# A change to a kernel

A Trainium2 kernel in raw Bass for eight cores. Each change is traced through the code before it is run; then its result is given, and at the end why.

## The inputs

From the reference program:

~~~python
kernel_name = 'mk_macaron_d1_jaxref_r8_2299a0'
~~~

The reference program's inputs, by name, type and shape, before any split over the cores:

~~~text
L0_attn_x: float32 [4, 1024, 128]
L0_attn_Wq: float32 [128, 128]
L0_attn_bq: float32 [128]
L0_attn_Wk: float32 [128, 128]
L0_attn_bk: float32 [128]
L0_attn_Wv: float32 [128, 128]
L0_attn_bv: float32 [128]
L0_attn_Wo: float32 [128, 128]
L0_attn_bo: float32 [128]
L0_ffn_Wg: float32 [128, 8]
L0_ffn_bg: float32 [8]
L0_ffn_W1: float32 [8, 128, 512]
L0_ffn_b1: float32 [8, 512]
L0_ffn_W2: float32 [8, 512, 128]
L0_ffn_b2: float32 [8, 128]
~~~

## The kernel

This version passes the check below. Parts that the changes do not touch are left out, as marked.

~~~python
from contextlib import ExitStack
import numpy as np
import concourse.bass as bass
import concourse.mybir as mybir
F32 = mybir.dt.float32
F32R = mybir.dt.float32r
U32 = mybir.dt.uint32
ALU = mybir.AluOpType
ACT = mybir.ActivationFunctionType
AX = mybir.AxisListType
P = 128
D = 128
B, S = 4, 1024
CORES = 8
CORES_PER_SEQ = CORES // B
OWN = S // CORES_PER_SEQ
TILES = S // P
EPS = 1e-5
E = 8
F = 512
HC = F // P
CH = 512
CT = CH // P
W_RING = 4
# ... lines 25 to 31 stand in the diff
BUSY_LOGITS = 2, 3
BUSY_TAIL = 4
BUSY = {("turn_xn",): 6, ("turn_max",): 1}
BUSY |= {("max", 1, n): 1 if n < 4 else 2 for n in range(8)}
BUSY_EARLY, BUSY_SCORES = 4, 4
BUSY_DEN = 13
OWN_FIRST = 1
UNIT = 2
LAG = 2
H, DH = 16, 8
HG = 4
G = H // HG
SLOT = P // HG
ROWS = SLOT // DH
# ... lines 46 to 48 left out
QT = OWN // P
# ... lines 50 to 60 left out
def wait(eng, sem, n):
    if n > 0:
        eng.wait_ge(sem, n)
# ... lines 64 to 76 left out
    def sem(self, name):
        return self.ctx.enter_context(self.nc.semaphore(f"{self.tag}_{name}"))
class Kept:
    def __init__(self, nc, ctx):
        k = Scope(nc, ctx, "kept")
        self.x_all = k.sb("x_all", [P, TILES * D])
        self.cst = k.sb("cst", [P, C_END])
        self.ident = self.cst[:, C_ID:C_ID + P]
        self.half_power = k.sb("half_power", [P, CT])
        self.w_hi = k.sb("w_hi", [P, E, 2 * F], F32R)
        self.w_lo = k.sb("w_lo", [P, E, 2 * F], F32R)
# ... lines 88 to 93 left out
        self.xn_t = self.turned[:, 0:2, :]
        halves = self.turned[:, :, :].rearrange("p (n a) (b s) -> p n (a b) s", n=2, b=2)
        self.xn_keys, self.own_keys = halves[:, 0], halves[:, 1]
        self.region = k.sb("region", [P, W_RING * 2 * F])
        self.raw = [self.region[:, 0:OWN], self.region[:, OWN:OWN + S]]
        self.xn_others = self.region[:, 3 * F:4 * F]
        self.att_w_raw = self.region[:, (W_RING // 2) * 2 * F:][:, 0:MATS * D].rearrange("p (m d) -> p m d", m=MATS)
        self.att_w = [k.sb(f"att_w_{p}", [P, MATS, D], F32R) for p in ("hi", "lo")]
        self.wo = k.sb("wo", [P, G, D])
        self.b_qk = k.sb("b_qk", [P, MATS])
        self.b_v = k.sb("b_v", [P, 1])
        self.wo_flat = k.sb("wo_flat", [P, D])
        self.b_o = k.sb("b_o", [P, D])
        self.rope = k.sb("rope", [P, 2, S])
        self.xn = k.sb("xn", [P, QT, D])
        self.att_stats = k.sb("att_stats", [P, QT, 6])
        self.att_mean_var = k.sb("att_mean_var", [P, QT, 2])
        self.att_var_eps = k.sb("att_var_eps", [P, QT])
        self.att_rstd = k.sb("att_rstd", [P, QT])
# ... lines 113 to 117 left out
        self.neg_max_part = k.sb("neg_max_part", [P, 2, QT, HG])
# ... lines 119 to 121 left out
        self.var_ready = k.sem("var_ready")
        self.rstd_ready = k.sem("rstd_ready")
        self.xn_ready = k.sem("xn_ready")
        self.xhi_ready = k.sem("xhi_ready")
        self.xlo_ready = k.sem("xlo_ready")
# ... lines 127 to 134 left out
def part(h):
    return slice(h * OWN, (h + 1) * OWN)
def att_statistics(dve, kept, h):
    base = 2 * QT * h
    for t in range(QT):
        at = slice(h * OWN + t * P, h * OWN + (t + 1) * P)
        dve.bn_stats(kept.att_stats[:, t, :], kept.x_all[:, at]).then_inc(kept.ln_step, 1)
    dve.wait_ge(kept.ln_step, base + QT)
    for t in range(QT):
        dve.bn_aggr(kept.att_mean_var[:, t, :], kept.att_stats[:, t, :]).then_inc(kept.ln_step, 1)
    dve.wait_ge(kept.ln_step, base + 2 * QT)
    dve.tensor_scalar(kept.att_var_eps[:, :], kept.att_mean_var[:, :, 1], EPS, None, ALU.add).then_inc(kept.var_ready, 1)
def att_root(pool, kept, h):
    pool.wait_ge(kept.var_ready, h + 1)
    pool.tensor_tensor(kept.att_rstd[:, :], kept.att_var_eps[:, :], kept.half_power[:, :], ALU.pow).then_inc(kept.rstd_ready, 1)
def att_normalise(dve, kept, h):
    dve.wait_ge(kept.rstd_ready, h + 1)
    for t in range(QT):
        at = slice(h * OWN + t * P, h * OWN + (t + 1) * P)
        dve.tensor_scalar(kept.xn[:, t, :], kept.x_all[:, at], kept.att_mean_var[:, t, 0:1],
                          kept.att_rstd[:, t:t + 1], ALU.subtract, ALU.mult).then_inc(kept.xn_ready, 1)
def project(pe, kept, out, m, h):
    if h == 1:
        return pe.matmul(out, kept.att_w_raw[:, m, :], kept.xn_others, start=True, stop=True)
    return three_pass(pe, out, [w[:, m, :] for w in kept.att_w], [kept.xn_t[:, p, part(h)] for p in range(2)], True, True)
def rotate(dve, kept, m, h, made, swapped, filled, read):
    a, b = kept.xn[:, :, :].rearrange("p t d -> p (t d)"), kept.raw[m][:, part(h)]
# ... lines 162 to 168 stand in the diff
    dve.tensor_tensor(high, a, b, ALU.add).then_inc(kept.high_ready[m], 1)
    dve.wait_ge(kept.high_ready[m], h + 1)
# ... lines 171 to 176 stand in the diff
def slot_rows(kept, n):
    return kept.cst[:, C_SLOT:C_SLOT + HG].unsqueeze(2).to_broadcast([P, HG, n])
def fill_spread(pool, kept):
    pool.memset(kept.spread[:, :].bitcast(F32), 0.0).then_inc(kept.spread_filled, 1)
    pool.wait_ge(kept.spread_filled, 1)
    out = kept.spread[:, ROWS:].rearrange("p (j c) -> p j c", j=HG)[:, :, 0:SLOT:ROWS]
    pool.tensor_copy(out, kept.ident[:, 0:HG * DH].rearrange("p (j d) -> p j d", j=HG)).then_inc(kept.spread_filled, 1)
def spread(kept, j, r):
    return kept.spread[:, j * P + ROWS - r:(j + 1) * P + ROWS - r]
def place_queries(sp, kept, out, g, done):
    rows = slice(g * P // ROWS, (g + 1) * P // ROWS)
    for r, p in enumerate((kept.high, kept.high, kept.low)):
        sp.dma_start(out[r::ROWS, :].bitcast(F32), p[QUERY][rows, :].bitcast(F32)).then_inc(done, 16)
def place_keys(sp, kept, out, g, j, h, done, low_waited=None):
    rows = slice((g * HG + j) * DH, (g * HG + j + 1) * DH)
    for r, p in ((0, kept.high), (2, kept.high), (1, kept.low)):
        if p is kept.low and low_waited is not None:
            sp.wait_ge(*low_waited)
        sp.dma_start(out[j * SLOT + r:(j + 1) * SLOT:ROWS, j, :].bitcast(F32),
                     p[KEY][rows, part(h)].bitcast(F32)).then_inc(done, 16)
def ffn_phase(nc, tag, kept, n_tokens, ffn, first, c_dram, out_dram):
    NCH = n_tokens // CH
    LAST = NCH * E - 1
    x_all, ident, w_hi, w_lo, xn_t = kept.x_all, kept.ident, kept.w_hi, kept.w_lo, kept.xn_t
    iota = kept.cst[:, C_IOTA:C_IOTA + CT * E].rearrange("p (t e) -> p t e", e=E)
    with ExitStack() as ctx:
        ph = Scope(nc, ctx, tag)
        if first:
            w_raw = kept.region[:, :].rearrange("p (r f) -> p r f", r=W_RING)
            b_rows = ph.sb("b_rows", [BIASES, P])
        h = ph.sb("h", [P, H_RING, HC, CH])
        h_hi = ph.sb("h_hi", [P, 2, HC, CH], F32R)
        h_lo = ph.sb("h_lo", [P, 2, HC, CH], F32R)
        y_part = ph.sb("y_part", [P, 2, CH])
        y_sum = ph.sb("y_sum", [P, NCH, CH])
        stats = ph.sb("stats", [P, CT, 6])
        mean_var = ph.sb("mean_var", [P, CT, 2])
        var_eps = ph.sb("var_eps", [P, CT])
        rstd = ph.sb("rstd", [P, CT])
        xn = kept.xn
        xn_whole = ph.sb("xn_whole", [P, CH])
# ... lines 218 to 229 left out
        numerator = ph.sb("numerator", [P, CT, E])
        comb = ph.sb("comb", [P, CT, E])
        last_weight = ph.sb("last_weight", [P, CT])
        c_rows = ph.sb("c_rows", [E, CH])
        c_wide = ph.sb("c_wide", [P, C_RING, CH])
        h_ps = ph.psum("h_ps", [P, HC, CH])
        y_ps = ph.psum("y_ps", [P, 2, CH])
        t_ps = ph.psum("t_ps", [P, CH])
        g_bank = ph.psum("g_bank", [P, CH])
        y_last = y_part[:, LAST % 2, :]
        def last_ps(t):
            return h_ps[:, t, 0:P]
        def own_pair(n):
            return h_ps[:, 2 * n:2 * n + 2, :]
# ... lines 244 to 250 stand in the diff
        w_high = ph.sem("w_high")
        w_high_act = ph.sem("w_high_act")
        w_split = ph.sem("w_split")
        dve_step = ph.sem("dve_step")
        var_ready = ph.sem("var_ready")
        rstd_ready = ph.sem("rstd_ready")
        xn_ready = ph.sem("xn_ready")
        t_filled = ph.sem("t_filled")
        t_drained = ph.sem("t_drained")
        xhi_ready = ph.sem("xhi_ready")
        xlo_ready = ph.sem("xlo_ready")
        g_filled = ph.sem("g_filled")
        shift_ready = ph.sem("shift_ready")
        logit_read = ph.sem("logit_read")
        exp_ready = ph.sem("exp_ready")
        comb_ready = ph.sem("comb_ready")
        h_filled = ph.sem("h_filled")
        gelu_done = ph.sem("gelu_done")
        c_stored = ph.sem("c_stored")
        c_copied = [ph.sem(f"c_copied{s}") for s in range(C_RING)]
        y_taken = ph.sem("y_taken")
        y_turned = ph.sem("y_turned")
        sums_added = ph.sem("sums_added")
        half_ready = ph.sem("half_ready")
        hi_ready = ph.sem("hi_ready")
        lo_ready = ph.sem("lo_ready")
        w2_done = ph.sem("w2_done")
        y_scaled = ph.sem("y_scaled")
        y_added = ph.sem("y_added")
# ... lines 280 to 285 stand in the diff
            swapped_filled = ph.sem("swapped_filled")
            bias_filled = ph.sem("bias_filled")
            bias_added = ph.sem("bias_added")
            own_max_filled = ph.sem("own_max_filled")
            own_max_read = ph.sem("own_max_read")
        LOADS = 4
        FILLED = 4 * first
        t_uses = [("xn", -1)] + [("gate", -1)] * (not first)
        for k in range(NCH):
            more = k + 1 < NCH
            t_uses += [("xn", k)] * more + [("gate", k)] * more + [("y", k)] * more
        t_uses += [("att_xn", NCH), ("att_key", NCH), ("att_query", NCH)] * first + [("y", NCH - 1)]
        def t_use(what, k):
            return t_uses.index((what, k))
        UNITS = HC // UNIT
        def unit(n):
            return slice(n * UNIT, (n + 1) * UNIT)
# ... lines 303 to 313 stand in the diff
            def store_rows(k):
                if first and k == 0:
                    sp.wait_ge(gate_taken, 1)
                else:
                    sp.wait_ge(t_drained, t_use("gate", k - 1) + 1)
                sp.dma_start(c_dram[k], c_rows[:, :]).then_inc(c_stored, 16)
                sp.wait_ge(c_stored, 16 * (k + 1))
            def widen(i):
                k, e = divmod(i, E)
                if i >= C_RING:
# ... lines 324 to 346 stand in the diff
                            widen(i)
                sp.dma_start(kept.b_qk[:, :], ffn["b_qk"]).then_inc(kept.att_loaded, 16)
                sp.dma_start(kept.rope[:, :, :], ffn["rope"].rearrange("p (m s) -> p m s", m=2)).then_inc(kept.att_loaded, 16)
                sp.dma_start(kept.b_v[:, :], ffn["b_v"].rearrange("(d o) -> d o", o=1)).then_inc(kept.att_loaded, 16)
                sp.dma_start(kept.wo_flat[:, :], ffn["Wo"]).then_inc(kept.att_loaded, 16)
# ... lines 352 to 358 stand in the diff
                        store_rows(i // E)
                    widen(i)
                sp.wait_ge(kept.first_filled, 2)
                sp.wait_ge(kept.low_ready[KEY], 1)
                for j in range(HG):
                    if j == 1:
                        sp.wait_ge(kept.low_ready[QUERY], 1)
                        place_queries(sp, kept, kept.first_query, 0, kept.query_placed[0])
                    place_keys(sp, kept, kept.own_keys, 0, j, 0, kept.own_placed[j])
            else:
                store_rows(0)
# ... lines 370 to 376 stand in the diff
        def _(pool):
            if first:
                pool.memset(kept.wo[:, :, :], 0.0).then_inc(filled, 1)
                pool.memset(kept.half_power[:, :], -0.5).then_inc(filled, 1)
                pool.memset(kept.e_base[:, :, :], float(np.e)).then_inc(filled, 1)
                pool.memset(kept.ones_row[:, :], 1.0).then_inc(filled, 1)
# ... lines 383 to 390 stand in the diff
            root(0)
            if first:
                pool.wait_ge(constants_loaded, 16)
                fill_spread(pool, kept)
            exponential(0)
            for k in range(1, NCH):
                root(k)
                exponential(k)
            if first:
                att_root(pool, kept, 0)
        @block.vector
        def _(dve):
            steps = [0]
            def step(ins):
                ins.then_inc(dve_step, 1)
                steps[0] += 1
# ... lines 407 to 422 stand in the diff
                dve.wait_ge(xhi_ready, k + 1)
                dve.wait_ge(t_drained, t_use("xn", k - 1) + 1)
                dve.tensor_tensor(xn_t[:, 1, tokens(k)], xn_whole[:, :], xn_t[:, 0, tokens(k)].bitcast(F32),
                                  ALU.subtract).then_inc(xlo_ready, 1)
            def wide(ap, n=E):
                return ap.unsqueeze(2).to_broadcast([P, CT, n])
            def gate_shift(k):
                dve.wait_ge(g_filled, k + 1)
                for t in range(CT):
                    step(dve.max(top[:, t, :], g_ps[:, t, :]))
                settled()
                dve.tensor_tensor(shifted[:, :, 0:E], g_ps[:, :, :], wide(top[:, :, 0]), ALU.subtract).then_inc(shift_ready, 1)
                dve.tensor_tensor(shifted[:, :, E], top[:, :, 1], top[:, :, 0], ALU.subtract).then_inc(shift_ready, 1)
            def gate_places(k):
                for t in range(CT):
                    step(dve.max_index(top_at[:, t, :], top[:, t, :], g_ps[:, t, :]))
                settled()
                dve.tensor_copy(top_atf[:, :, :], top_at[:, :, 0:2]).then_inc(logit_read, 1)
                dve.wait_ge(logit_read, k + 1)
                step(dve.tensor_tensor(hit[:, :, :, :], iota.unsqueeze(2).to_broadcast([P, CT, 2, E]),
                                       top_atf[:, :, :].unsqueeze(3).to_broadcast([P, CT, 2, E]), ALU.is_equal))
            def gate_weights(k):
                dve.wait_ge(exp_ready, k + 1)
                settled()
                step(dve.tensor_reduce(e_sum[:, :], e_logit[:, :, 0:E], AX.X, ALU.add))
                step(dve.tensor_scalar(e_two[:, :], e_logit[:, :, E], 1.0, None, ALU.add))
                step(dve.tensor_tensor(second_part[:, :, :], hit[:, :, 1, :], wide(e_logit[:, :, E]), ALU.mult))
                settled()
                step(dve.scalar_tensor_tensor(denominator[:, :], e_sum[:, :], 1e-8, e_two[:, :], ALU.mult, ALU.add))
                step(dve.tensor_tensor(numerator[:, :, :], hit[:, :, 0, :], second_part[:, :, :], ALU.add))
                settled()
                step(dve.reciprocal(reciprocal[:, :], denominator[:, :]))
                settled()
# ... lines 456 to 460 left out
            def scale_result(i):
# ... lines 462 to 465 left out
                dve.scalar_tensor_tensor(out, y_ps[:, i % 2, :], kept.b_col[:, E * HC + e:E * HC + e + 1],
                                         c_wide[:, i % C_RING, :], ALU.add, ALU.mult).then_inc(y_scaled, 1)
            def sum_result(i):
                k, e = divmod(i, E)
                if e == 0:
                    return
                dve.wait_ge(y_scaled, i + 1)
                wait(dve, y_added, added(i - 1))
                dve.tensor_tensor(y_sum[:, k, :], y_sum[:, k, :], y_part[:, i % 2, :], ALU.add).then_inc(y_added, 1)
            def hidden_low(i, n):
                dve.wait_ge(hi_ready, UNITS * i + (n + 1))
                wait(dve, w2_done, i - 1)
                c = unit(n)
                dve.tensor_tensor(h_lo[:, i % 2, c], h[:, i % H_RING, c], h_hi[:, i % 2, c].bitcast(F32),
                                  ALU.subtract).then_inc(lo_ready, 1)
            def add_result(k):
# ... lines 482 to 513 stand in the diff
                for e in range(E):
                    i = k * E + e
                    if i > LAG:
                        scale_result(i - LAG - 1)
                    if not first_chunk and e == LAG:
                        sum_result(i - LAG - 1)
                    if first and last and e == 5:
                        dve.wait_ge(kept.xhi_ready, 1)
                        dve.tensor_tensor(xn_t[:, 1, part(0)], t_ps[:, :], xn_t[:, 0, part(0)].bitcast(F32),
                                          ALU.subtract).then_inc(t_drained, 1)
                    if not last and e == 0:
                        if first:
                            dve.wait_ge(x_rest, 16)
                        layernorm_stats(k + 1)
                    if not last and e == 1:
                        layernorm_apply(k + 1)
# ... lines 530 to 541 left out
                    if not first_chunk and e == 2:
                        add_result(k - 1)
                        if first and last:
                            dve.wait_ge(t_drained, t_use("y", k - 1) + 1)
                            att_statistics(dve, kept, 0)
                    if first and last and e == 3:
                        att_normalise(dve, kept, 0)
                        dve.wait_ge(bias_filled, 1)
                        dve.tensor_tensor(kept.b_o[:, :], kept.b_o[:, :], g_bank[:, 0:D], ALU.add).then_inc(bias_added, 1)
                    if first and last and e in (5, 6):
                        m, what = ((KEY, "att_key"), (QUERY, "att_query"))[e - 5]
                        n = t_use(what, NCH) + 1
# ... lines 554 to 560 left out
                    if first and first_chunk and e + SPLIT_AHEAD < E:
                        split(e + SPLIT_AHEAD)
                    if first and first_chunk and e + SPLIT_AHEAD == E:
                        dve.tensor_copy(kept.own_keys, slot_rows(kept, OWN)).then_inc(kept.first_filled, 1)
                        last_rows = ident.rearrange("p (j d r) -> p j d r", j=HG, r=ROWS)[:, :, :, ROWS - 1]
                        dve.tensor_reduce(kept.max_rows[:, :], last_rows, AX.X, ALU.add).then_inc(kept.max_rows_filled, 1)
# ... lines 567 to 586 left out
            def add_tiles():
                k = NCH - 1
                dve.wait_ge(t_filled, t_use("y", k) + 1)
                dve.tensor_tensor(x_all[:, tokens(k)], x_all[:, tokens(k)], t_ps[:, :], ALU.add).then_inc(sums_added, 1)
                dve.wait_ge(sums_added, 1)
                dve.wait_ge(half_ready, 1)
                for t in range(CT):
                    at = slice(k * CH + t * P, k * CH + (t + 1) * P)
                    dve.wait_ge(y_turned, t + 1)
                    ins = dve.scalar_tensor_tensor(x_all[:, at], last_ps(t), last_weight[:, t:t + 1], x_all[:, at], ALU.mult, ALU.add)
# ... lines 597 to 600 left out
        def _(act):
            def transposed_high(k, n):
                act.wait_ge(t_filled, n + 1)
                act.activation(xn_t[:, 0, tokens(k)], t_ps[:, :], ACT.Copy).then_inc(xhi_ready, 1)
                wait(act, xlo_ready, k)
# ... lines 606 to 615 left out
            def gelu(k, e, n):
                i = k * E + e
                if i >= H_RING:
                    act.wait_ge(lo_ready, UNITS * (i - H_RING) + n + 1)
                for c in range(n * UNIT, (n + 1) * UNIT):
                    act.wait_ge(h_filled, first + HC * i + (c + 1))
                    act.activation(h[:, i % H_RING, c, :], h_ps[:, c, :], ACT.Gelu_apprx_tanh,
                                   bias=kept.b_col[:, e * HC + c:e * HC + c + 1]).then_inc(gelu_done, 1)
            def hidden_high(i, n):
                act.wait_ge(gelu_done, HC * i + (n + 1) * UNIT)
                wait(act, w2_done, i - 1)
                act.activation(h_hi[:, i % 2, unit(n)], h[:, i % H_RING, unit(n)], ACT.Copy).then_inc(hi_ready, 1)
            def weights_high(e):
                act.wait_ge(w_loaded[e % W_RING], 32)
# ... lines 630 to 644 stand in the diff
                    i = k * E + e
                    if not last and e == 3:
# ... lines 647 to 652 stand in the diff
                        if i > 0:
                            hidden_high(i - 1, n)
                        if first_chunk and (e, n) == (GATE_AT + 1, int(first)):
                            gate_out(0, t_use("gate", -1) if not first else None)
                        if not last and (e, n) == (E - 1, UNITS - 1):
                            gate_out(k + 1, t_use("gate", k))
            bodies(body)
            for n in range(UNITS):
                hidden_high(LAST, n)
            act.wait_ge(w2_done, LAST + 1)
            act.wait_ge(y_added, added(LAST - 2))
            for t in range(CT):
                at = slice(t * P, (t + 1) * P)
                act.activation(y_last[:, at], y_ps[:, LAST % 2, at], ACT.Identity,
                               bias=kept.b_col[:, E * HC + E - 1:E * HC + E]).then_inc(y_taken, 1)
        @block.tensor
        def _(pe):
# ... lines 670 to 674 left out
            def turn_xn(k, n):
                def tile(t):
                    pe.wait_ge(xn_ready, CT * k + t + 1)
                    return pe.transpose(t_ps[:, t * P:(t + 1) * P], xn[:, t, :], ident)
                turn(n, tile)
            def logit_bias(k):
                wait(pe, logit_read, k)
                pe.matmul(g_ps[:, :, :], kept.ones_row[:, :], kept.bg_row[:, :].unsqueeze(1).to_broadcast([1, CT, E]),
                          start=True, stop=False)
            def logits(k, n):
                pe.wait_ge(t_drained, n + 1)
                for t in range(CT):
                    ins = pe.matmul(g_ps[:, t, :], xn_whole[:, t * P:(t + 1) * P], kept.wg[:, :], start=False, stop=t == CT - 1)
                ins.then_inc(g_filled, 1)
# ... lines 689 to 695 left out
                turn(n, lambda t: pe.transpose(t_ps[0:E, t * P:(t + 1) * P], comb[:, t, :], ident))
            def turn_result(k):
                pe.wait_ge(y_added, added(k * E + E - 1 - (k == NCH - 1)))
                turn(t_use("y", k), lambda t: pe.transpose(t_ps[:, t * P:(t + 1) * P], y_sum[:, k, t * P:(t + 1) * P], ident))
            def first_product(k, e):
                i = k * E + e
                def block(c, passes):
                    at = slice(c * P, (c + 1) * P)
                    return three_pass(pe, h_ps[:, c, :], [w_hi[:, e, at], w_lo[:, e, at]],
                                      [xn_t[:, p, tokens(k)] for p in range(2)], True, True, passes)
                if i == 0:
                    if first:
                        pe.wait_ge(w_high, 1)
                    pe.wait_ge(xhi_ready, 1)
# ... lines 710 to 734 stand in the diff
            def second_product(i):
                e = i % E
                wait(pe, y_scaled, i - 1)
                for c in range(HC):
                    if c % UNIT == 0:
                        pe.wait_ge(lo_ready, UNITS * i + c // UNIT + 1)
                    at = slice(F + c * P, F + (c + 1) * P)
                    ins = three_pass(pe, y_ps[:, i % 2, :], [w_hi[:, e, at], w_lo[:, e, at]],
                                     [h_hi[:, i % 2, c, :], h_lo[:, i % 2, c, :]], c == 0, c == HC - 1)
                ins.then_inc(w2_done, 1)
            if first:
                pe.wait_ge(filled, FILLED)
                keep_busy(pe, h_ps[:, 0, :], kept.wo[:, 0, :], kept.wo[:, :, :].rearrange("p t c -> p (t c)"), BUSY_FFN[0])
                pe.wait_ge(constants_loaded, 16)
                turn_xn(0, t_use("xn", -1))
                keep_busy(pe, h_ps[:, 0, :], kept.wo[:, 0, :], kept.wo[:, :, :].rearrange("p t c -> p (t c)"), BUSY_LOGITS[0])
            else:
                logit_bias(0)
                keep_busy(pe, h_ps[:, HC - 1, :], kept.w_hi[:, 0, 0:P], kept.w_hi[:, 0, 0:CH], BUSY_FFN[1])
                turn_xn(0, t_use("xn", -1))
                keep_busy(pe, h_ps[:, 0, :], kept.w_hi[:, 0, 0:P], kept.w_hi[:, 0, 0:CH], BUSY_LOGITS[1])
            def body(k, first_chunk, last):
# ... lines 757 to 763 stand in the diff
                    if not last and e == E - 1:
                        turn_gate(k + 1, t_use("gate", k))
                    if not first_chunk and e == LAG:
                        turn_result(k - 1)
                    if first and last and e == 4:
                        pe.wait_ge(kept.xn_ready, QT)
                        turn(t_use("att_xn", NCH), lambda t: pe.transpose(t_ps[:, t * P:(t + 1) * P], kept.xn[:, t, :], ident))
                    if first and last and e == 2:
                        pe.wait_ge(kept.att_loaded, 16 * ATT_LOADS)
                        pe.wait_ge(logit_read, NCH)
                        pe.matmul(g_bank[:, 0:D], kept.b_v[:, :].to_broadcast([P, P]), kept.wo_flat[:, :], start=True,
                                  stop=True).then_inc(bias_filled, 1)
                    if first and last and e in (5, 6):
                        m, what = ((KEY, "att_key"), (QUERY, "att_query"))[e - 5]
                        pe.wait_ge(kept.att_w_split, 2)
                        pe.wait_ge(bias_added, 1)
                        pe.wait_ge(t_drained, t_use(what, NCH))
# ... lines 781 to 784 left out
                    if not first and e == GATE_AT + 1:
                        turn_gate(0, t_use("gate", -1))
# ... lines 787 to 793 left out
                    if not last and e == 2:
                        turn_xn(k + 1, t_use("xn", k))
                    if not last and e == 3:
                        logit_bias(k + 1)
                        logits(k + 1, t_use("xn", k))
            def own_maximum(n):
                if n == 0:
                    pe.wait_ge(kept.query_placed[0], 16 * PARTS)
                    pe.wait_ge(gelu_done, HC * NCH * E)
                    pe.wait_ge(kept.own_placed[0], 16 * PARTS)
                for q in (2 * n, 2 * n + 1):
                    ins = pe.matmul(h_ps[:, q, :], kept.first_query[:, q * P:(q + 1) * P], kept.own_keys[:, 0, :],
# ... lines 806 to 819 left out
            if first:
                keep_busy(pe, y_ps[:, 0, :], kept.w_hi[:, 0, 0:P], kept.w_hi[:, 0, 0:CH], BUSY_TAIL)
def attention_phase(nc, tag, kept):
    x_all, ident = kept.x_all, kept.ident
    with ExitStack() as ctx:
        ph = Scope(nc, ctx, tag)
# ... lines 826 to 834 left out
        neg_max = ph.sb("neg_max", [P, QT, HG])
        max_cols = ph.sb("max_cols", [P, QT, P])
# ... lines 837 to 847 left out
        filled = ph.sem("filled")
# ... lines 849 to 870 left out
        UNITS = HG * QT * 2
# ... lines 872 to 874 left out
        def unit(u):
            j, rest = divmod(u, 2 * QT)
            return j, rest // 2, rest % 2
        PAIRS_OF_MAX = HG * QT // 2
# ... lines 879 to 889 left out
        def start_count(u):
            if u == ("values",):
                return readers["values"]
            return sum(readers.get(v[0], 1) for v in start[:start.index(u) + 1] if start_slot[v] == start_slot[u])
# ... lines 894 to 927 left out
        def out_tile(s, q):
            return ring_ps[:, q, 0:D] if s == G - 1 else ring_ps[:, RING - 1, q * D:(q + 1) * D]
        block = ctx.enter_context(nc.Block())
        @block.sync
        def _(sp):
# ... lines 933 to 937 left out
            for j in range(HG):
                rows = slice((HG + j) * DH, (HG + j + 1) * DH)
                for r, p in enumerate((kept.high, kept.low, kept.high)):
                    sp.dma_start(both[j * SLOT + r:(j + 1) * SLOT:ROWS, :, j, :].bitcast(F32),
                                 p[KEY][rows, :].bitcast(F32).rearrange("p (h s) -> p h s", h=2)).then_inc(key_placed[j], 16)
# ... lines 943 to 962 left out
        def _(pool):
            pool.memset(query[1][:, :].bitcast(F32), 0.0).then_inc(query_filled, 1)
            att_root(pool, kept, 1)
            pool.wait_ge(kept.xn_ready, 2 * QT)
            for h in range(2):
                at = slice(h * QT, (h + 1) * QT)
                pool.memset(value[:, at, :, :], 0.0).then_inc(value_filled, 1)
                pool.wait_ge(value_filled, 2 * h + 1)
                pool.memset(value[:, at, :, SUM_ROW:SUM_ROW + 1], 1.0).then_inc(value_filled, 1)
            pool.memset(max_cols[:, :, :], 0.0).then_inc(filled, 1)
# ... lines 973 to 983 left out
            x = x_all[:, part(0)].rearrange("p (t d) -> p t d", d=D)
            pool.tensor_tensor(x, x, kept.b_o[:, :].unsqueeze(1).to_broadcast([P, QT, D]), ALU.add).then_inc(bo_added, 1)
# ... lines 986 to 989 left out
        def _(dve):
            def start_maximum(h, n):
                u = ("max", h, n)
                j, q = divmod(2 * n, QT)
# ... lines 994 to 1011 left out
            def queries_with_max(t, bank, drained):
                dve.tensor_tensor(query_max[:, t % 2, :], query[t % 2][:, :].bitcast(F32), bank, ALU.add).then_inc(drained, 1)
# ... lines 1014 to 1044 left out
            dve.wait_ge(filled, 1)
# ... lines 1046 to 1053 left out
            def add_output(bank, done):
                dve.wait_ge(bo_added, 1)
                dve.tensor_tensor(x_all[:, part(0)], x_all[:, part(0)], bank, ALU.add).then_inc(done, 1)
# ... lines 1057 to 1077 left out
            tiles = [slice(q * P, (q + 1) * P) for q in range(QT)]
            for at in tiles:
                dve.tensor_tensor(head_sum[:, s % 2, at], o_ps[:, at], den_back[:, at], ALU.mult).then_inc(head_scaled, 1)
            dve.wait_ge(out_added, 1)
            for q, at in enumerate(tiles):
                dve.wait_ge(out_done, q + 2)
                dve.tensor_tensor(x_all[:, at], x_all[:, at], out_tile(s, q), ALU.add).then_inc(out_added, 1)
        @block.scalar
        def _(act):
# ... lines 1087 to 1098 left out
            def take_values(h):
# ... lines 1100 to 1102 left out
                act.activation(value[:, h * QT:(h + 1) * QT, :, 0::ROWS],
                               start_banks(u)[:, h, :].rearrange("p (t h d) -> p t h d", t=QT, h=H), ACT.Copy).then_inc(start_drained(u), 1)
# ... lines 1105 to 1113 left out
            for g in range(G):
                for p in range(POS):
# ... lines 1116 to 1122 left out
                    else:
                        heads = slice(pair * PAIR, (pair + 1) * PAIR)
# ... lines 1125 to 1130 left out
        def _(pe):
            def busy(out, n):
                keep_busy(pe, out, kept.w_hi[:, 0, 0:P], kept.w_hi[:, 0, 0:OWN], n)
            def make(u):
# ... lines 1135 to 1137 left out
                if u[0] == "turn_xn":
                    pe.wait_ge(kept.xn_ready, 2 * QT)
                    for t in range(QT):
                        ins = pe.transpose(first[:, t * P:(t + 1) * P], kept.xn[:, t, :], ident)
# ... lines 1142 to 1145 left out
                elif u[0] == "place":
# ... lines 1147 to 1149 left out
                    for j in heads:
                        for r in (0, 2):
                            pe.matmul((first, second)[j % 2], spread(kept, j, r), kept.high[KEY][:, part(1)], start=r == 0, stop=False)
                    pe.wait_ge(kept.low_ready[KEY], 2)
                    for j in heads:
                        ins = pe.matmul((first, second)[j % 2], spread(kept, j, 1), kept.low[KEY][:, part(1)], start=False, stop=True)
                elif u[0] == "max":
                    j, q = divmod(2 * u[2], QT)
# ... lines 1158 to 1165 left out
                elif u[0] == "turn_max":
                    pe.wait_ge(max_ready, 1)
                    for q in range(QT):
                        ins = pe.transpose(first[:, q * P:(q + 1) * P], max_cols[:, q, :], ident)
                ins.then_inc(pro_filled, 1)
            def value_tile(n):
                h, t = divmod(n, QT)
                u = ("values",)
                out = start_banks(("values",))[:, h, t * D:(t + 1) * D]
                at = slice(n * P, (n + 1) * P)
                if h == 1:
                    ins = pe.matmul(out, kept.xn_others[:, t * P:(t + 1) * P], kept.att_w_raw[:, VALUE, :], start=True, stop=True)
                else:
                    ins = three_pass(pe, out, [kept.xn_t[:, p, at] for p in range(2)], [w[:, VALUE, :] for w in kept.att_w], True, True)
                if t == QT - 1:
# ... lines 1181 to 1191 left out
            def turn_max(t):
# ... lines 1193 to 1195 left out
                for q in range(QT):
# ... lines 1197 to 1204 left out
            def score(g, p, n):
# ... lines 1206 to 1220 left out
                pe.matmul(out, keys[g % len(keys)][k // QT][:, pair * PAIR + n, k % QT * P:(k % QT + 1) * P], query_max[:, g % 2, :],
# ... lines 1222 to 1230 left out
            def packed_outputs():
                for done in packed_done:
                    pe.wait_ge(done, 16)
                for q in range(QT):
# ... lines 1235 to 1237 left out
            def last_outputs():
                s = G - 1
                for q in range(QT):
# ... lines 1241 to 1243 left out
            for u in start[:-1]:
# ... lines 1245 to 1247 left out
                if u[0:2] == ("max", 1) and u[2] < QT:
                    value_tile(QT + u[2])
# ... lines 1250 to 1277 left out
def program(nc, a, out):
    with ExitStack() as ctx:
        kept = Kept(nc, ctx)
        c_dram = [nc.dram_tensor(f"combine_weights{n}", (E, CH), F32, kind="Internal").ap() for n in range(3)]
# ... lines 1282 to 1293 left out
def rotary_table(order):
# ... lines 1295 to 1298 left out
    table = np.stack((np.cos(angle), sign * np.sin(angle)), axis=1)
    return np.tile(table, (H, 1, 1)).reshape(P, 2 * S).astype(np.float32)
def shared_arrays(inputs):
    a = {n: np.ascontiguousarray(inputs["L0_ffn_" + n]) for n in ("Wg", "bg", "W1", "b1", "W2", "b2")}
    swapped = np.arange(D) ^ 1
# ... lines 1304 to 1306 left out
    a["b_qk"] = np.stack((q, k, q[swapped], k[swapped], v), axis=1)
# ... lines 1308 to 1312 left out
def core_arrays(x, core):
    order = token_order(core)
    return {"x": np.ascontiguousarray(x[core // CORES_PER_SEQ][order]), "rope": rotary_table(order)}
def kernel(**inputs):
# ... lines 1317 to 1324 left out
    out = nc.dram_tensor("out_0", (OWN, D), F32, kind="ExternalOutput").ap()
    program(nc, args, out)
    r = run_bass_kernel_spmd(nc, [{f"in_{n}": v for n, v in a.items()} for a in arrays], core_ids=list(range(CORES)))
    return np.concatenate([r.results[core]["out_0"] for core in range(CORES)]).reshape(B, S, D)
~~~

## The check

Each version is built for the chip and then run in the instruction-level simulator with its race detector on. The run must end, and the outputs must be finite and agree with the reference within bounds. A version can fail by a data race, a semaphore race, a deadlock, NaN or inf, wrong values, a read of memory that it has not written, or a refusal by the build. The simulator fills memory that was never written with NaN and refuses most reads of bytes that still belong to an earlier tile.

## Change 1, to the kernel above

~~~diff
--- before.py
+++ after.py
@@ -25,7 +25,7 @@
 H_RING = 2
 C_RING = 4
 SPLIT_AHEAD = 3
-SPLIT_BY_ACT = 1,
+SPLIT_BY_ACT = 2,
 GATE_AT = 1
 BIASES = E * HC + E
 BUSY_FFN = 4, 12
@@ -162,7 +162,7 @@
     high = kept.high[m][:, part(h)]
     for table, (out, bank, w) in enumerate(((a, made, m), (b, swapped, m + 2))):
         dve.wait_ge(*filled[table])
-        dve.scalar_tensor_tensor(out, bank, kept.b_qk[:, w:w + 1], kept.rope[:, table, part(h)],
+        dve.scalar_tensor_tensor(by_tile(out), by_tile(bank), kept.b_qk[:, w:w + 1], turn_table(kept, table, h),
                                  ALU.add, ALU.mult).then_inc(read[table][0], 1)
     for sem, n in read:
         dve.wait_ge(sem, n)
@@ -171,6 +171,10 @@
     dve.tensor_tensor(b, a, b, ALU.add).then_inc(kept.sum_ready[m], 1)
     dve.wait_ge(kept.sum_ready[m], h + 1)
     dve.tensor_tensor(kept.low[m][:, part(h)], b, high.bitcast(F32), ALU.subtract).then_inc(kept.low_ready[m], 1)
+def turn_table(kept, table, h):
+    return kept.rope[:, table, part(h)].rearrange("p (s t) -> p t s", t=QT)
+def by_tile(ap):
+    return ap.rearrange("p (t s) -> p t s", t=QT)
 def keep_busy(pe, out, left, right, n):
     for _ in range(n):
         pe.matmul(out, left, right, start=True, stop=True)
@@ -244,7 +248,7 @@
         g_ps = g_bank[:, 0:CT * E].rearrange("p (t e) -> p t e", e=E)
         loaded = ph.sem("loaded")
         constants_loaded = ph.sem("constants_loaded")
-        x_first = ph.sem("x_first")
+        x_first = [ph.sem(f"x_first{n}") for n in range(2 * first)]
         x_rest = ph.sem("x_rest")
         w_loaded = [ph.sem(f"w_loaded{r}") for r in range(W_RING)]
         filled = ph.sem("filled")
@@ -280,6 +284,7 @@
         stored = ph.sem("stored")
         b_ready = ph.sem("b_ready")
         if first:
+            w1_first = ph.sem("w1_first")
             gate_turned = ph.sem("gate_turned")
             gate_taken = ph.sem("gate_taken")
             swapped_read = ph.sem("swapped_read")
@@ -303,11 +308,29 @@
         def added(i):
             k, e = divmod(i, E)
             return k * (E - 1) + e
+        def half(n):
+            return range(n * CT // 2, (n + 1) * CT // 2)
+        def columns(n):
+            return slice(n * CT // 2, (n + 1) * CT // 2)
         def tokens(k):
             return slice(k * CH, (k + 1) * CH)
         def bodies(body):
             for k in range(NCH):
                 body(k, first_chunk=k == 0, last=k == NCH - 1)
+        def load_x(eng, n):
+            rows = ffn["x"][0:CH, :].rearrange("(p t) d -> p t d", p=P)
+            eng.dma_start(x_all[:, 0:CH].rearrange("p (t d) -> p t d", d=D)[:, columns(n), :],
+                          rows[:, columns(n), :]).then_inc(x_first[n], 16)
+        def load_w1(eng, e):
+            eng.dma_start(w_raw[:, e % W_RING, 0:F], ffn["W1"][e]).then_inc(w1_first if e == 0 else w_loaded[e % W_RING], 16)
+        def load_w2(eng, e):
+            eng.dma_start(w_raw[:, e % W_RING, F:2 * F].rearrange("p (c d) -> p c d", d=D),
+                          ffn["W2"][e].rearrange("(c p) d -> p c d", p=P)).then_inc(w_loaded[e % W_RING], 16)
+        def w_count(e):
+            return 32 * (e // W_RING + 1) - 16 * (e % W_RING == 0)
+        def split_count(e):
+            return e + 2
+        W1_PART, W2_PART, BOTH = slice(0, F), slice(F, 2 * F), slice(0, 2 * F)
         block = ctx.enter_context(nc.Block())
         @block.sync
         def _(sp):
@@ -324,23 +347,24 @@
                     sp.wait_ge(y_scaled, i - C_RING + 1)
                 sp.dma_start(c_wide[:, i % C_RING, :], c_dram[k][e, :].partition_broadcast(P)).then_inc(c_copied[i % C_RING], 16)
             if first:
-                sp.dma_start(x_all[:, 0:CH].rearrange("p (t d) -> p t d", d=D),
-                             ffn["x"][0:CH, :].rearrange("(t p) d -> p t d", p=P)).then_inc(x_first, 16)
+                load_x(sp, 0)
                 sp.dma_start(kept.cst[:, :], ffn["constants"]).then_inc(constants_loaded, 16)
                 for e in range(E):
                     if e >= W_RING:
-                        sp.wait_ge(w_split, e - W_RING + 1)
-                    sp.dma_start(w_raw[:, e % W_RING, 0:F], ffn["W1"][e]).then_inc(w_loaded[e % W_RING], 16)
-                    sp.dma_start(w_raw[:, e % W_RING, F:2 * F].rearrange("p (c d) -> p c d", d=D),
-                                 ffn["W2"][e].rearrange("(c p) d -> p c d", p=P)).then_inc(w_loaded[e % W_RING], 16)
+                        sp.wait_ge(w_split, split_count(e - W_RING))
+                    if e > 0:
+                        load_w1(sp, e)
+                        load_w2(sp, e)
                     if e == 0:
                         sp.dma_start(b_rows[0:E * HC, :], ffn["b1"].rearrange("e (c p) -> (e c) p", p=P)).then_inc(loaded, 16)
                         sp.dma_start(b_rows[E * HC:BIASES, :], ffn["b2"]).then_inc(loaded, 16)
                         sp.dma_start(kept.bg_row[:, :], ffn["bg"].rearrange("(o e) -> o e", o=1)).then_inc(loaded, 16)
                         sp.dma_start(kept.wg[:, :], ffn["Wg"]).then_inc(loaded, 16)
+                    if e == 1:
+                        load_w2(sp, 0)
                     if e == 2:
                         sp.dma_start(x_all[:, CH:].rearrange("p (t d) -> p t d", d=D),
-                                     ffn["x"][CH:, :].rearrange("(t p) d -> p t d", p=P)).then_inc(x_rest, 16)
+                                     ffn["x"][CH:, :].rearrange("(p t) d -> p t d", p=P)).then_inc(x_rest, 16)
                     if e == E - 3:
                         store_rows(0)
                         for i in range(C_RING):
@@ -352,7 +376,7 @@
                 sp.dma_start(kept.b_o[:, :], ffn["b_o"].partition_broadcast(P)).then_inc(kept.att_loaded, 16)
                 for g in range(G):
                     sp.dma_start(kept.wo[0::ROWS, g, :], ffn["Wo"][g * P // G:(g + 1) * P // G, :]).then_inc(kept.att_loaded, 16)
-                sp.wait_ge(w_split, E)
+                sp.wait_ge(w_split, split_count(E - 1))
                 sp.dma_start(kept.att_w_raw, ffn["W"].rearrange("m d n -> d m n")).then_inc(kept.att_loaded, 16)
                 for i in range(C_RING, NCH * E):
                     if i % E == 0:
@@ -370,7 +394,7 @@
                 for i in range(E):
                     widen(i)
                 sp.wait_ge(t_drained, t_use("y", 0) + 1)
-                sp.dma_start(out_dram.rearrange("(t p) d -> p t d", p=P),
+                sp.dma_start(out_dram.rearrange("(p t) d -> p t d", p=P),
                              x_all[:, tokens(0)].rearrange("p (t d) -> p t d", d=D)).then_inc(stored, 16)
                 sp.wait_ge(stored, 16)
         @block.gpsimd
@@ -383,8 +407,10 @@
                 pool.memset(kept.first_query[:, :].bitcast(F32), 0.0).then_inc(kept.first_filled, 1)
                 pool.wait_ge(filled, FILLED)
             def root(k):
-                pool.wait_ge(var_ready, k + 1)
-                pool.tensor_tensor(rstd[:, :], var_eps[:, :], kept.half_power[:, :], ALU.pow).then_inc(rstd_ready, 1)
+                for n in range(2):
+                    pool.wait_ge(var_ready, 2 * k + n + 1)
+                    pool.tensor_tensor(rstd[:, columns(n)], var_eps[:, columns(n)], kept.half_power[:, columns(n)],
+                                       ALU.pow).then_inc(rstd_ready, 1)
             def exponential(k):
                 pool.wait_ge(shift_ready, 2 * (k + 1))
                 pool.tensor_tensor(e_logit[:, :, :], kept.e_base[:, :, :], shifted[:, :, :], ALU.pow).then_inc(exp_ready, 1)
@@ -407,16 +433,20 @@
             def settled():
                 dve.wait_ge(dve_step, steps[0])
             def layernorm_stats(k):
+                for n in range(2):
+                    if first and k == 0:
+                        dve.wait_ge(x_first[n], 16)
+                    for t in half(n):
+                        step(dve.bn_stats(stats[:, t, :], x_all[:, k * CH + t * P:k * CH + (t + 1) * P]))
+                    settled()
+                    for t in half(n):
+                        step(dve.bn_aggr(mean_var[:, t, :], stats[:, t, :]))
+                    settled()
+                    dve.tensor_scalar(var_eps[:, columns(n)], mean_var[:, columns(n), 1], EPS, None, ALU.add).then_inc(var_ready, 1)
+            def layernorm_apply(k):
                 for t in range(CT):
-                    step(dve.bn_stats(stats[:, t, :], x_all[:, k * CH + t * P:k * CH + (t + 1) * P]))
-                settled()
-                for t in range(CT):
-                    step(dve.bn_aggr(mean_var[:, t, :], stats[:, t, :]))
-                settled()
-                dve.tensor_scalar(var_eps[:, :], mean_var[:, :, 1], EPS, None, ALU.add).then_inc(var_ready, 1)
-            def layernorm_apply(k):
-                dve.wait_ge(rstd_ready, k + 1)
-                for t in range(CT):
+                    if t in (half(0)[0], half(1)[0]):
+                        dve.wait_ge(rstd_ready, 2 * k + 1 + t // (CT // 2))
                     dve.tensor_scalar(xn[:, t, :], x_all[:, k * CH + t * P:k * CH + (t + 1) * P], mean_var[:, t, 0:1],
                                       rstd[:, t:t + 1], ALU.subtract, ALU.mult).then_inc(xn_ready, 1)
             def transposed_low(k):
@@ -482,32 +512,35 @@
                 n = t_use("y", k)
                 dve.wait_ge(t_filled, n + 1)
                 dve.tensor_tensor(x_all[:, tokens(k)], x_all[:, tokens(k)], t_ps[:, :], ALU.add).then_inc(t_drained, 1)
-            def split_high(e):
-                dve.wait_ge(w_loaded[e % W_RING], 32 * (e // W_RING + 1))
-                dve.tensor_copy(w_hi[:, e, :], w_raw[:, e % W_RING, :]).then_inc(w_high, 1)
+            highs = [0]
+            def split_high(e, at):
+                dve.tensor_copy(w_hi[:, e, at], w_raw[:, e % W_RING, at]).then_inc(w_high, 1)
+                highs[0] += 1
             def split(e):
-                if e not in SPLIT_BY_ACT:
-                    split_high(e)
-                split_low(e)
-            def split_low(e):
                 if e in SPLIT_BY_ACT:
                     dve.wait_ge(w_high_act, SPLIT_BY_ACT.index(e) + 1)
                 else:
-                    dve.wait_ge(w_high, sum(n not in SPLIT_BY_ACT for n in range(e + 1)))
-                dve.tensor_tensor(w_lo[:, e, :], w_raw[:, e % W_RING, :], w_hi[:, e, :].bitcast(F32),
+                    dve.wait_ge(w_loaded[e % W_RING], w_count(e))
+                    split_high(e, BOTH)
+                split_low(e, BOTH)
+            def split_low(e, at):
+                dve.wait_ge(w_high, highs[0])
+                dve.tensor_tensor(w_lo[:, e, at], w_raw[:, e % W_RING, at], w_hi[:, e, at].bitcast(F32),
                                   ALU.subtract).then_inc(w_split, 1)
-            if first:
-                dve.wait_ge(x_first, 16)
             layernorm_stats(0)
             layernorm_apply(0)
             if first:
-                split_high(0)
+                dve.wait_ge(w1_first, 16)
+                split_high(0, W1_PART)
+                split_low(0, W1_PART)
             transposed_low(0)
             if first:
-                split_low(0)
+                split(1)
+                dve.wait_ge(w_loaded[0], w_count(0))
+                split_high(0, W2_PART)
+                split_low(0, W2_PART)
             gate_shift(0)
             if first:
-                split(1)
                 split(2)
             gate_places(0)
             def body(k, first_chunk, last):
@@ -630,15 +663,15 @@
                 act.activation(w_hi[:, e, :], w_raw[:, e, :], ACT.Copy).then_inc(w_high_act, 1)
             def load_gelu_table():
                 act.activation(spare[:, :], kept.ones_row[0:1, 0:1], ACT.Gelu_apprx_tanh)
-            if not first:
-                load_gelu_table()
+            if first:
+                load_x(act, 1)
+                load_w1(act, 0)
+                act.wait_ge(filled, FILLED)
+            load_gelu_table()
             transposed_high(0, t_use("xn", -1))
             if first:
                 act.wait_ge(h_filled, 1)
                 act.activation(kept.b_col[:, :], y_ps[:, 1, 0:BIASES], ACT.Copy).then_inc(b_ready, 1)
-                act.wait_ge(filled, FILLED)
-                load_gelu_table()
-                weights_high(1)
                 act.wait_ge(b_ready, 1)
             def body(k, first_chunk, last):
                 for e in range(E):
@@ -647,6 +680,8 @@
                         transposed_high(k + 1, t_use("xn", k))
                     for n in range(UNITS):
                         gelu(k, e, n)
+                        if first and i == 0 and n == 0:
+                            weights_high(2)
                         if first and last and (e, n) == (4, UNITS - 1):
                             act.wait_ge(t_filled, t_use("att_xn", NCH) + 1)
                             act.activation(xn_t[:, 0, part(0)], t_ps[:, :], ACT.Copy).then_inc(kept.xhi_ready, 1)
@@ -710,25 +745,21 @@
                     for c in range(HC):
                         block(c, range(1))
                     if first:
-                        turn_biases()
-                        logit_bias(0)
-                    logits(0, t_use("xn", -1))
-                    if first:
-                        pe.wait_ge(xlo_ready, 1)
-                        for c in range(HC):
-                            pe.matmul(h_ps[:, c, :], w_hi[:, e, c * P:(c + 1) * P], xn_t[:, 1, tokens(k)], start=False, stop=False)
                         pe.wait_ge(w_split, 1)
-                        for c in range(HC):
-                            pe.matmul(h_ps[:, c, :], w_lo[:, e, c * P:(c + 1) * P], xn_t[:, 0, tokens(k)], start=False,
-                                      stop=True).then_inc(h_filled, 1)
-                        return
+                    else:
+                        logits(0, t_use("xn", -1))
                     for c in range(HC):
                         block(c, range(1, 2))
+                    if first:
+                        turn_biases()
                     pe.wait_ge(xlo_ready, 1)
                 for c in range(HC):
                     if i > 0:
                         pe.wait_ge(gelu_done, HC * i + (c + 1 - HC))
                     block(c, range(2, 3) if i == 0 else range(3)).then_inc(h_filled, 1)
+                if first and i == 0:
+                    logit_bias(0)
+                    logits(0, t_use("xn", -1))
             def turn_biases():
                 pe.wait_ge(loaded, 16 * LOADS)
                 pe.transpose(y_ps[:, 1, 0:BIASES], b_rows[:, :], ident[0:BIASES, 0:BIASES]).then_inc(h_filled, 1)
@@ -757,7 +788,7 @@
                 for e in range(E):
                     i = k * E + e
                     if first and first_chunk and e > 0:
-                        pe.wait_ge(w_split, e + 1)
+                        pe.wait_ge(w_split, split_count(e))
                     if not first_chunk and e == 0:
                         pe.wait_ge(xlo_ready, k + 1)
                     first_product(k, e)
~~~

### Trace

1. The hunks, in order.
- `SPLIT_BY_ACT` goes from expert 1 to expert 2.
- `rotate` reads `rope` through `turn_table`, and takes `out` and `bank` through `by_tile`.
- `x_first` becomes two semaphores; `w1_first` is new.
- New helpers: `half`, `columns`, `load_x`, `load_w1`, `load_w2`, `w_count`, `split_count`.
- The SP queue loses the first W1 load, moves W2 of expert 0 behind expert 1's loads, and waits on `split_count`. Token layout becomes `(p t)` on loads and on the store.
- `root`, `layernorm_stats` and `layernorm_apply` work in two halves of columns.
- DVE splits expert 0 in two parts, `W1_PART` and `W2_PART`, with `split(1)` between them.
- ACT issues two DMAs and loads the gelu table early; `weights_high(2)` follows the first gelu unit.
- PE reorders passes for i = 0 and waits on `split_count(e)`.

2. Token order. Is the table in step with the new layout? With `"(p t) d -> p t d"`, p = 128 and t = 4, column t*128+p of a chunk holds token 4p+t. `turn_table` maps `rope` columns `"(s t) -> t s"` with t = 4, so position (t, s) reads column 4s+t. `by_tile` splits `out` and `bank` as (t s). These agree for each half of 512. Keys and values both derive from the same permuted `xn`, so the attention sums only see a relabelling, and the final store uses `(p t)` over OWN = 512 rows. The operands are now [P, 4, 128], still on DVE with one PSUM input. Closed.

3. The x halves. `half(0)` is 0..1 and `half(1)` is 2..3; `columns` are 0:2 and 2:4. SP's `load_x(sp, 0)` increments `x_first[0]`, ACT's `load_x(act, 1)` increments `x_first[1]`, and `layernorm_stats(0)` waits 16 on each before its half. One DMA per semaphore, so the 16 is unambiguous. In phase two the list is empty, but the access sits behind `first and k == 0`. Closed.

4. `var_ready` and `rstd_ready` counts. For k = 0, DVE gives 1 and 2; `root(0)` waits 1 and 2 and gives `rstd_ready` 1 and 2. `layernorm_apply(0)` waits 1 at t = 0 and 2 at t = 2. For k = 1 the values are 3 and 4, and 3 and 4. `var_eps` is rewritten for k = 1 only after DVE saw `rstd_ready` 2, so Pool's reads are over. Closed by those waits.

5. PE and ACT for i = 0. Could they wait on each other? PE's first pass waits `w_high` 1, given by `split_high(0, W1_PART)`. Its second waits `w_split` 1, given by `split_low(0, W1_PART)`. `turn_biases` waits `loaded` 64, whose four DMAs come at e == 0 on SP with no blocking wait before them. The third pass waits `xlo_ready` 1, from `transposed_low(0)`. The printed DVE order gives all of these before `gate_shift(0)` waits for the logits. ACT waits `h_filled` 1 for the biases, then gelu c = 0 waits `h_filled` 2, then `weights_high(2)`. DVE reaches `split(2)` after `gate_shift(0)` and waits `w_high_act` 1. No cycle. `load_gelu_table` reads `ones_row` after `filled` 4. Closed.

6. `w_loaded` counts. Slot 0 receives W2 of expert 0 (16), then W1 and W2 of expert 4 (48). `w_count(0)` = 32-16 = 16 and `w_count(4)` = 64-16 = 48. Slot 1: `w_count(1)` = 32, `w_count(5)` = 64. The totals match.

7. `w_split` order. DVE's first increments run as follows.
- `split_low(0, W1_PART)` gives 1.
- `split(1)` gives 2.
- `split_low(0, W2_PART)` gives 3.
- `split(2)` gives 4.
- Then `split(3)` gives 5, up to `split(7)` with 9.

`split_count(e)` is e+2: 2, 3, 4, 5, up to 9. For experts 2 to 7 it is exact; for expert 1 it is one more than needed. For expert 0 it is 2, while expert 0's slot is finished only at 3.

8. Who uses `split_count(0)`? SP at e = 4: `sp.wait_ge(w_split, split_count(e - W_RING))`, that is `w_split >= 2`. It then issues `load_w1(sp, 4)` into `w_raw[:, 0, 0:F]` and `load_w2(sp, 4)` into `w_raw[:, 0, F:2 * F]`. W1's part was last read by the increment to 1, so the first load is ordered.

W2's part is another matter. After the increment to 2, DVE still has `dve.wait_ge(w_loaded[0], w_count(0))`, then `split_high(0, W2_PART)` and `split_low(0, W2_PART)`, both reading `w_raw[:, 0, F:2F]`.

Could another wait on SP hold the load back? Between e = 0 and e = 4 the printed SP lines only issue DMAs; `store_rows(0)` comes at e = 5, too late. Nothing orders expert 4's W2 write after the DVE reads: the only release is 2, and those reads follow it.

9. The same place, write against write. Expert 0's W2 DMA is issued at e == 1 behind expert 1's two loads. `w_split` 2 proves only that expert 1's loads and W1 of expert 0 landed. The Trainium skill's DMA page says two DMAs through one engine are not ordered in their writes, and that the completion semaphore is what orders them; SP never waits for it here. So the two W2 writes to slot 0 are unordered too.

The wait `w_loaded[0] >= 16` can also be filled partly by expert 4's loads, a semaphore race from the same cause. The data conflict needs no unusual timing: the release at 2 comes directly before the reads on DVE.

10. PE on expert 0's second product. It reads `w_hi` and `w_lo` at F onward for expert 0. By LAG = 2 it is expected behind expert 2's `w_split >= 4`, which exceeds 3; the exact call line is not printed. No further fault rests on it. Expert 1's product waits 3, above its own 2.

11. Weighing. Layout, halves, the gate reorder and the table load hold up. The ring release of slot 0 is one increment short because expert 0 is split in two with expert 1 between. The forecast is a data race on the W2 half of slot 0, between expert 4's load and DVE's split of expert 0; a report of the linked semaphore race on `w_loaded[0]` is the second possibility.

Verdict before the run: it fails with a data race (chance of passing: 5 in 100).

### Result

The version failed with a semaphore race.

~~~text
SemaphoreRace: SP (I-67) increments semaphore 128:ffn1_w_loaded0 from 16 to 32 and is not ordered after DVE (I-203)'s wait for it >= 16, which can be met by SP (I-60) (incremented it to 16) and also by this update: on hardware the wait may pass after either.
~~~

## Trying a fix

Steps 8 and 9 found this fault: I-60 is expert 0's W2 load, I-67 expert 4's first load, I-203 DVE's wait for `w_count(0)`, 16. `split_count(0)` must be 3, the increment after that wait and the W2 reads; its SP call is the only one short.

~~~diff
--- before.py
+++ after.py
@@ -330,5 +330,5 @@
             return 32 * (e // W_RING + 1) - 16 * (e % W_RING == 0)
         def split_count(e):
-            return e + 2
+            return max(e + 2, 3)
         W1_PART, W2_PART, BOTH = slice(0, F), slice(F, 2 * F), slice(0, 2 * F)
         block = ctx.enter_context(nc.Block())
~~~

SP now issues expert 4's loads after `w_split` 3, which DVE gives behind its wait for 16 and both W2 reads; this orders the semaphore and the data. No cycle arises, since DVE needs only loads issued before that SP wait or by ACT, and Pool, ACT and PE work that needs none of experts 4 to 7. Other values of `split_count` stay the same. The remaining risk is a second fault in the PE or ACT reorder, or in left-out lines, that the first report hid. Chance of passing: 88 in 100.

The patched version passed the check.

The run confirms that release 3 for slot 0 removes the reported race and that no other fault shows in the check; the patched version was not run on a chip. The patch cures the fault and keeps the change whole. It gives up only the early start of expert 4's loads, which was the fault. `split_count(1)` stays at 3, one above need, as the change had it.

## Why change 1 failed

The rule for a `>=` wait that counts DMA increments: an increment that the wait did not count must be ordered after that wait, or after the increments that it did count. Before the change `w_split` rose once per expert, after its whole split, and so protected slot 0. After the change `w_split` 2 is given before DVE's wait for 16 and does not show that I-60 has landed, so the increment of I-67 had neither order.

A chip would be exposed too: the Trainium skill's DMA page says that two DMAs in flight on one semaphore can meet a wait with early completions of the later one, so DVE could split W2 bytes that have not landed.

The trace in hindsight. Steps 7 to 9 reach the cause, and step 9 names the semaphore race. Step 11 then ranked the data race first without asking which DMA of expert 4 comes first. SP issues `load_w1(sp, e)` before `load_w2(sp, e)`. As step 8 says, the W1 write to `w_raw[:, 0, 0:F]` is already ordered by `w_split` 1, so that first DMA conflicts with no data access, yet its completion adds to `w_loaded[0]`. The W2 write comes one DMA later.

Step 6 closed too soon with "The totals match": 16 and 48 are right as sums, but the step did not ask whether the next increment waits for the earlier wait.

The named W2 data race is real in the code, though the message does not report it. The patched version lacks it, because 3 follows `split_low(0, W2_PART)`.

To carry over. When one slot's loads are consumed in parts with another slot's work between, check that a release of the whole slot waits for at least the count given after the last part. Then take the released DMAs in issue order: each one's semaphore increment must be ordered after earlier waits on that semaphore, or after the increments that they counted, and its data write must be ordered after earlier reads and writes of the same bytes.
